# A change to a kernel

A Trainium2 kernel in raw Bass. Each change is traced through the code before it is run; then its result is given, and at the end why.

## The inputs

From the reference program:

~~~python
kernel_name = 'mk_vit_tower_d1_tok_img2048_r4_05d85d'
~~~

The reference program's inputs, by name, type and shape:

~~~text
x: float32 [32, 64, 64, 2]
L0_tok_A: float32 [64, 64, 64, 2]
L0_tok_B: float32 [64, 64, 2]
L0_tok_log_dt: float32 [64, 1]
L0_attn_wq: float32 [512, 512]
L0_attn_wk: float32 [512, 512]
L0_attn_wv: float32 [512, 512]
L0_attn_wo: float32 [512, 512]
L0_attn_fq1_w: float32 [32, 32]
L0_attn_fq1_b: float32 [32]
L0_attn_fq2_w: float32 [32, 32]
L0_attn_fq2_b: float32 [32]
L0_attn_fk1_w: float32 [32, 32]
L0_attn_fk1_b: float32 [32]
L0_attn_fk2_w: float32 [32, 32]
L0_attn_fk2_b: float32 [32]
L0_attn_norm_w: float32 [32]
L0_ffn_gate_w: float32 [512, 32]
L0_ffn_w_gate: float32 [32, 512, 192]
L0_ffn_w_up: float32 [32, 512, 192]
L0_ffn_w_down: float32 [32, 192, 512]
~~~

## The kernel

This version passes the check below. Parts that the changes do not touch are left out, as marked.

~~~python
import concourse.bass as bass
from concourse import mybir
from contextlib import ExitStack
def s4_attention_moe_tower(
    nc: bass.Bass,
    a_rows: bass.AP,
    a_cols: bass.AP,
    b_col: bass.AP,
    c_col: bass.AP,
    log_dt: bass.AP,
    wq_t: bass.AP,
    wk_t: bass.AP,
    wv_t: bass.AP,
    wo_t: bass.AP,
    feat_t: bass.AP,
    feat_b: bass.AP,
    norm_w: bass.AP,
    gate_w: bass.AP,
    w_in: bass.AP,
    w_down: bass.AP,
    out: bass.AP,
):
# ... lines 23 to 25 left out
    ALU = mybir.AluOpType
    ACT = mybir.ActivationFunctionType
    AX = mybir.AxisListType.X
    ds = bass.ds
    HEADS, NST, CH, L = 64, 64, 32, 512
    T, D = CH * HEADS, L
    KC = D // 128
    DK, NH = 32, 16
    CHUNK = HEADS
    HPC = 128 // DK
    E, TOPK = 32, 8
    CAP = 2 * (T * TOPK // E)
    SUBS, HPS = 4, 4
    HPI = SUBS * HPS
    K_TURNS = HEADS // HPI
    TPG = 4
    GT = TPG * 128
    GROUPS = T // GT
    INTER = 192
    GU = 2 * INTER
    WROW = KC * GU + D
    WSLOT = WROW + D
    WSLOTS = 4
    TPE = CAP // 128
    COLS = E * TPE
    NB = 8
    TILES = -(-(T * TOPK // 128 + E - 1) // NB) * NB
    XROW = D + E
    EPS = 1e-5
    SCALE = float(DK) ** -0.5
    ctx = ExitStack()
    with ctx:
        def sb(name, shape, dt=fp32):
            return ctx.enter_context(nc.sbuf_tensor(name, shape, dt))
        def sem(name):
            return ctx.enter_context(nc.semaphore(name))
        def sems(name, n):
            return [sem(f"{name}{i}") for i in range(n)]
        psum = [ctx.enter_context(nc.psum_tensor(f"bank{i}", [128, 512], fp32)) for i in range(8)]
        h0_dram = nc.dram_tensor("h0_dram", [CH, HEADS, KC, 128], fp32, kind="Internal").ap()
        h0_tok = h0_dram.rearrange("c h b l -> (c h) (b l)")
        x_dram = nc.dram_tensor("x_dram", [T + 128, XROW], fp32, kind="Internal").ap()
        slot_dram = nc.dram_tensor("slot_dram", [128 * COLS, 1], i32, kind="Internal").ap()
# ... lines 69 to 73 left out
        head_mean = sb("head_mean", [128, 128])
        woT = sb("woT", [128, KC, D])
        gwT = sb("gwT", [128, KC, E])
        blk = sb("blk", [128, 4, 128])
        fb = sb("fb", [128, 4])
        fbs = sb("fbs", [128, 1])
# ... lines 80 to 86 left out
        bcol = sb("bcol", [128, HEADS])
        carry = sb("carry", [128, E])
        epsc = sb("epsc", [128, 1])
        spare = sb("spare", [128, 2])
        zrow = sb("zrow", [128, XROW])
        e8 = sb("e8", [128, TPG, E], i32)
        tok = sb("tok", [128, TPG], i32)
# ... lines 94 to 111 left out
        until_i = sb("until_i", [1, E], i32)
        wts_sb = sb("wts_sb", [128, WSLOTS * WSLOT])
        idxc = [sb(f"idxc{i}", [128, 1], u32) for i in range(NB)]
        REGION = 27 * 1024 + 128
        region = sb("region", [128, REGION])
        used = [0]
        def carve(*shape):
            n = 1
            for s in shape:
                n *= s
            a = region[:, used[0]:used[0] + n]
            used[0] += n
            assert used[0] <= REGION, used[0]
            names = "abcd"[:len(shape)]
            if len(shape) == 1:
                return a
            spec = f"p ({' '.join(names)}) -> p {' '.join(names)}"
            return a.rearrange(spec, **{k: v for k, v in zip(names[1:], shape[1:])})
        RX = carve(HPI, 256)
        TY = carve(HPI, 256)
# ... lines 132 to 138 left out
        used[0] = 0
        xn = carve(TPG, D)
        xT = carve(KC, GT)
        qb = carve(KC, GT)
        kb = carve(KC, GT)
        vb = carve(TPG, D)
        at_f1 = used[0]
        f1 = carve(2, GT)
        at_sT = used[0]
        sT = carve(TPG, HPC, KC, CHUNK)
        at_sq = used[0]
        sq = carve(2, GT)
        rt = carve(2, GT)
        end_sq = used[0]
        oT = carve(2, 2, KC, 128)
        end_oT = used[0]
        used[0] = at_f1
        ob = carve(2, GT)
        used[0] = at_sT
        xT2 = carve(KC, GT)
        used[0] = at_sq
        xn2 = carve(TPG, D)
        assert used[0] == end_sq
        used[0] = end_oT
        wqT = carve(KC, D)
        wkT = carve(KC, D)
        wvT = carve(KC, D)
        bst = carve(TPG, 6)
# ... lines 167 to 188 left out
        used[0] = 0
# ... lines 190 to 214 left out
        a_own = sem("a_own")
# ... lines 216 to 218 left out
        a_sq = sem("a_sq")
        a_on = sem("a_on")
# ... lines 221 to 223 left out
        a_xst = sem("a_xst")
# ... lines 225 to 245 left out
        NKR = 7
        Y1 = KR0 + NKR
        FIN = Y1 + 3
        LEVELS = FIN + 1
        SQUARES = [lv for lv in range(Y1) if lv != PL]
        TURNED = range(Y1 - 1)
# ... lines 252 to 256 left out
        def numbered(steps):
            return {step: n + 1 for n, step in enumerate(steps)}
        M_EV = numbered([(kind, lv) for kind, lv, u in k_order if u == 0])
        R_EV = [("x", -1)]
# ... lines 261 to 263 left out
        R_EV = numbered(R_EV + [("x", FIN)])
        T_EV = []
# ... lines 266 to 268 left out
        T_EV = numbered(T_EV + [("y", Y1 + i) for i in range(3)])
        NM_EV, NR_EV, NT_EV = len(M_EV), len(R_EV), len(T_EV)
        C_W2 = 3 * HPC + 2
        T_DVE = 14
        def gathered(t, u):
            return 16 * (t // NB + 1) if isinstance(t, int) else (16 // NB) * (t - u) + 16
        def heads_of(u):
            return range(u * HPS, (u + 1) * HPS)
        def sub(u):
            return slice(u * HPS, (u + 1) * HPS)
        PAIRS = TPG // 2
        last_products = [f"P.{j}" for j in range(1, TPG)]
        experts_in = [f"T2.{k}" for k in range(KC)] + ["LG"]
        def s_units(j):
            return [f"S.{j}.{i}" for i in range(HPC)]
        def attention_units(before):
            units = [f"T1.{k}" for k in range(KC)] + ["Q.0"]
            units += last_products if before else []
            units += ["Q.1", "Q.2", "Q.3", "K.0", "K.1", "K.2"]
            units += experts_in if before else []
            units += ["K.3"]
            for m in range(KC):
                units += [f"FQ1.{m}", f"FQ2.{m}", f"FK1.{m}", f"FK2.{m}"]
            units += ["V.0", "V.1"]
            units += ["POS"] if before else []
            units += ["V.2", "V.3"]
            units += s_units(0) + s_units(1) + s_units(2) + ["O.0.0", "O.0.1"] + s_units(3)
            units += ["N.0.0", "N.0.1", "O.1.0", "O.1.1", "P.0", "N.1.0", "N.1.1"]
            return units
        class Part:
            def __init__(self, units, before, group):
                self.units, self.before, self.group = units, before, group
                self.at, self.uses = {}, [0] * 8
                for n, name in enumerate(units):
                    self.at[name] = (n % 8, self.uses[n % 8])
                    self.uses[n % 8] += 1
            def count(self, name, g):
                b, c = self.at[name]
                return b, (g - self.group) * self.uses[b] + self.before[b] + c
            def after(self, runs):
                return [x + runs * y for x, y in zip(self.before, self.uses)]
        a_first = Part(attention_units(False), [0] * 8, 0)
        a_group = Part(attention_units(True), a_first.after(1), 1)
        a_last = Part(last_products + experts_in + ["POS"], a_group.after(GROUPS - 1), GROUPS)
        @block.sync
        def _(sp):
            sp.dma_start(dtb[:, :], log_dt[0, :].partition_broadcast(128)).then_inc(c_in, 16)
            sp.dma_start(bcol[:, :], b_col).then_inc(c_in, 16)
            def load_expert(e, slot):
                at = slot * WSLOT
                src = w_in[e] if isinstance(e, int) else w_in[ds(e, 1)].rearrange("a p n -> (a p) n")
                low = w_down[e] if isinstance(e, int) else w_down[ds(e, 1)].rearrange("a p n -> (a p) n")
                sp.dma_start(wts_sb[:, at:at + WROW], src).then_inc(f_win, 16)
                sp.dma_start(wts_sb[0:64, at + WROW:at + WSLOT], low).then_inc(f_win, 16)
            def load_turn(t):
                hs = ds(t * HPI, HPI) if not isinstance(t, int) else slice(t * HPI, (t + 1) * HPI)
                sp.dma_start(st_rlo, a_rows[:, hs, :]).then_inc(k_in, 16)
                sp.dma_start(st_rhi[0:64], a_rows[64:128, hs, :]).then_inc(k_in, 16)
                sp.dma_start(st_rhi[64:128], a_rows[0:64, hs, :]).then_inc(k_in, 16)
                sp.dma_start(st_tlo, a_cols[:, hs, :]).then_inc(k_in, 16)
                sp.dma_start(st_thi[0:64], a_cols[64:128, hs, :]).then_inc(k_in, 16)
                sp.dma_start(st_thi[64:128], a_cols[0:64, hs, :]).then_inc(k_in, 16)
                sp.dma_start(st_c, c_col[:, hs, :]).then_inc(k_in, 16)
            def store_turn(t):
                for u in range(SUBS):
                    sp.wait_ge(k_r[u], t * NR_EV + NR_EV)
                hs = ds(t * HPI, HPI) if not isinstance(t, int) else slice(t * HPI, (t + 1) * HPI)
                for b in range(KC):
                    sp.dma_start(h0_dram[:, hs, b, :], k_rows[32 * b:32 * b + 32]).then_inc(k_out, 16)
# ... lines 338 to 343 left out
            for i in range(HPC):
                r = slice(DK * i, DK * (i + 1))
                sp.dma_start(blk[r, :, r], feat_t).then_inc(c_w2, 16)
                sp.dma_start(fb[r, :], feat_b).then_inc(c_w2, 16)
                sp.dma_start(nwc[r, :], norm_w).then_inc(c_w2, 16)
            sp.dma_start(woT[:, :, :], wo_t).then_inc(c_w2, 16)
# ... lines 350 to 393 left out
            def link(ins):
                own[0] += 1
                ins.then_inc(c_poolx, 1)
                pool.wait_ge(c_poolx, own[0])
# ... lines 398 to 405 left out
            def first_t(it):
                pool.wait_ge(k_in, 112 * it + 112)
                for u in range(SUBS):
                    pool.wait_ge(k_mm[u], it * NM_EV + 1)
                    def dts(x, n):
                        return x[:, ds(it * HPI + u * HPS, HPS)].unsqueeze(2).to_broadcast([128, HPS, n])
                    pool.tensor_tensor(TY[:, sub(u), 0:64], st_tlo[:, sub(u), :], dts(hdn, NST), ALU.mult)
                    pool.tensor_tensor(TY[:, sub(u), 64:128], st_thi[:, sub(u), :], dts(hd, NST), ALU.mult)
                    pool.tensor_tensor(TY[:, sub(u), 128:160], st_c[:, sub(u), :], dts(hdn, CH), ALU.mult)\
                        .then_inc(k_ti[u], 1)
# ... lines 416 to 458 left out
            def gather(t, u):
                col = pool.value_load(step_i[1:2, ds(t, 1)], min_val=0, max_val=COLS)
                pool.tensor_copy(idxc[u][:, :], slots[:, ds(col, 1)].bitcast(u32)).then_inc(f_idx, 1)
                pool.wait_ge(f_idx, 1)
                pool.sem_inc(f_idx, -1)
                pool.indirect_dma_start(
                    out=xg[u], out_offset=None, in_=x_dram,
                    in_offset=bass.IndirectOffsetOnAxis(ap=idxc[u][:, 0:1], axis=0)).then_inc(f_xg[u], 16)
            def add_rows(t, u):
                pool.wait_ge(f_ye, t + 3)
                pool.sem_inc(p_seen, 1)
                pool.indirect_dma_start(
                    out=out, out_offset=bass.IndirectOffsetOnAxis(ap=idxc[u][:, 0:1], axis=0),
                    in_=ysb[u % 2], in_offset=None, compute_op=ALU.add).then_inc(f_scat, 16)
            def added(t):
                pool.wait_ge(f_scat, 16 * t + 16)
                pool.sem_inc(f_done, 1)
            for t in range(NB - 1):
                gather(t, t)
            def step(t, u):
                add_rows(t, u)
                if not isinstance(t, int) or t + NB - 1 < TILES:
                    gather(t + NB - 1, (u + NB - 1) % NB)
                added(t)
# ... lines 483 to 488 left out
        def _(pe):
# ... lines 490 to 536 left out
            def attention(part, g):
                def bank(name):
                    b, n = part.count(name, g)
                    pe.wait_ge(a_free[b], n + 1)
                    return psum[b]
                def filled(ins, name):
                    ins.then_inc(a_full[part.at[name][0]], 1)
                def taken(name):
                    b, n = part.count(name, g)
                    pe.wait_ge(a_free[b], n + 2)
                def all_taken(names):
                    for name in {part.at[name][0]: name for name in names}.values():
                        taken(name)
                for name in part.units:
# ... lines 551 to 563 left out
                    elif kind in ("Q", "K"):
                        m = ix[0]
                        wt = wqT if kind == "Q" else wkT
                        for k in range(KC):
                            if kind == "Q" and m == 0:
                                taken(f"T1.{k}")
                            last = pe.matmul(ps[:, :], wt[:, k, m * 128:(m + 1) * 128], xT[:, k, :],
                                             start=(k == 0), stop=(k == KC - 1))
                    elif kind == "V":
                        j = ix[0]
# ... lines 574 to 576 left out
                    elif kind in ("FQ1", "FQ2", "FK1", "FK2"):
                        m = ix[0]
                        src = qb if kind[1] == "Q" else kb
                        if kind[2] == "1":
                            taken(f"{kind[1]}.{m}")
                        f = (0 if kind[1] == "Q" else 2) + int(kind[2]) - 1
                        last = pe.matmul(ps[:, :], blk[:, f, :], src[:, m, :], start=True, stop=True)
                    elif kind == "S":
                        j, i = ix
                        r = slice(DK * i, DK * i + DK)
# ... lines 587 to 593 left out
                                                 kb[r, m, c], qb[r, m, c], start=True, stop=True,
                                                 tile_position=(DK * i, q * CHUNK))
                    elif kind == "O":
                        pair, q = ix
                        rows = slice(q * CHUNK, (q + 1) * CHUNK)
                        for jj in range(2):
                            j = 2 * pair + jj
                            all_taken([f"V.{j}"] + s_units(j))
                            pe.sem_inc(pe_seen, 1)
                            for m in range(KC):
                                c = (jj * KC + m) * CHUNK
                                for i in range(HPC):
                                    h = HPC * m + i
                                    last = pe.matmul(ps[DK * i:DK * (i + 1), c:c + CHUNK],
                                                     vb[rows, j, h * DK:(h + 1) * DK], sT[rows, j, i, m, :],
                                                     start=True, stop=True, tile_position=(q * CHUNK, DK * i))
                    elif kind == "N":
                        n = 2 * ix[0] + ix[1]
                        pe.wait_ge(a_sq, 2 * PAIRS * g + n + 1)
                        last = pe.matmul(ps[:, :], head_mean[:, :], sq[:, ix[1], :], start=True, stop=True)
                    elif kind == "P":
                        j = ix[0]
                        if j == 0:
                            pe.wait_ge(a_on, 2 * PAIRS * g + 2)
                        else:
                            pe.wait_ge(a_on, 2 * PAIRS * (g - 1) + 2 * (j // 2) + 2)
                        for k in range(KC):
                            last = pe.matmul(ps[:, :], oT[:, j // 2, j % 2, k, :], woT[:, k, :],
                                             start=(k == 0), stop=(k == KC - 1))
                    elif kind == "LG":
                        for j in range(TPG):
# ... lines 625 to 642 left out
            pe.wait_ge(t_dve, 1)
            pe.matmul(psum[0][0:E, 0:128], carry[:, :], ones[:, :], start=True, stop=True).then_inc(t_pe, 1)
            pe.wait_ge(t_dve, 3)
            pe.matmul(psum[1][:, 0:2 * E], ntc[:, :], ui[:, :, :].rearrange("p a b -> p (a b)"),
                      start=True, stop=True).then_inc(t_pe, 1)
            pe.wait_ge(t_dve, 10)
            pe.transpose(psum[2][0:2, 0:128], step_t[:, 0, :], ident[:, :])
            pe.transpose(psum[2][0:2, 128:256], step_t[:, 1, :], ident[:, :]).then_inc(t_pe, 1)
            for x in (f_xtf, f_gu, f_htf, f_y):
                pe.sem_inc(x, 2)
            pe.wait_ge(t_dve, T_DVE)
            def turn_inputs(t, u):
                pe.wait_ge(f_xg[u], gathered(t, u))
                pe.wait_ge(f_xt, t + 1)
                ps = psum[u % 2]
                for k in range(KC):
                    last = pe.transpose(ps[:, k * 128:(k + 1) * 128], xg[u][:, k * 128:(k + 1) * 128], ident[:, :])
                last.then_inc(f_xtf, 1)
            def expert_of(t):
                e = pe.value_load(step_i[0:1, ds(t, 1)], min_val=0, max_val=E - 1)
                return e, weights_of(t)
            def weights_of(t):
                return pe.value_load(woff_i[0:1, ds(t, 1)], min_val=0, max_val=(WSLOTS - 1) * WSLOT)
            def gate_up(t, u, e, at):
                pe.wait_ge(f_win, 32 * e + 32)
                pe.wait_ge(f_xt, t + 3)
                pe.wait_ge(f_h, t + 1)
                ps = psum[2 + u % 2]
                for k in range(KC):
                    last = pe.matmul(ps[:, 0:GU], xgT[u % 2][:, k, :], wts_sb[:, ds(at + k * GU, GU)],
                                     start=(k == 0), stop=(k == KC - 1))
                last.then_inc(f_gu, 1)
            def turn_products(t, u):
                pe.wait_ge(f_h, t + 3)
                pe.wait_ge(f_ht, t + 1)
                ps = psum[4 + u % 2]
                pe.transpose(ps[:, 0:128], hg[u % 2][:, 0:128], ident[:, :])
                pe.transpose(ps[0:64, 128:256], hg[u % 2][:, 128:192], ident[:, :]).then_inc(f_htf, 1)
            def down(t, u, at):
                pe.wait_ge(f_ht, t + 3)
                pe.wait_ge(f_ye, t + 1)
                ps = psum[6 + u % 2]
                pe.matmul(ps[:, :], hT[u % 2][:, 0, :], wts_sb[:, ds(at + KC * GU, D)], start=True, stop=False)
                pe.matmul(ps[:, :], hT[u % 2][0:64, 1, :], wts_sb[0:64, ds(at + WROW, D)], start=False, stop=True)\
                    .then_inc(f_y, 1)
# ... lines 688 to 714 left out
        def _(act):
            act.wait_ge(c_in, 32)
            act.activation(hd[:, :], dtb[:, :], ACT.Exp).then_inc(c_exp, 1)
            with act.Fori(0, K_TURNS) as it:
                for n in range(FIN * SUBS + 2):
                    lv, u = (n - 2) // SUBS, (n - 2) % SUBS
                    if n >= 2 and lv in TURNED:
                        beta = psum[2 * u + 1][:, :].rearrange("p (q n) -> p q n", q=HPS)
                        act.wait_ge(k_mm[u], it * NM_EV + M_EV["tr", lv] + 1)
                        act.activation(TY[:, sub(u), 0:128], beta[:, :, :], ACT.Copy).then_inc(k_t[u], 1)
                    lv, u = n // SUBS, n % SUBS
                    if lv in SQUARES:
# ... lines 727 to 729 left out
                    elif Y1 <= lv < FIN:
                        beta = psum[2 * u + 1][:, :].rearrange("p (q n) -> p q n", q=HPS)
                        c = 128 + CH * (lv - Y1 + 1)
                        act.wait_ge(k_mm[u], it * NM_EV + M_EV["mm", lv] + 1)
                        act.activation(TY[:, sub(u), c:c + CH], beta[:, :, 0:CH], ACT.Copy).then_inc(k_t[u], 1)
            def root(x, var, std, n):
                act.wait_ge(var, n)
                act.activation(x, x, ACT.Sqrt, bias=epsc[:, 0:1]).then_inc(std, 1)
            def attention(part, g, has_next):
                def full(name):
                    b, n = part.count(name, g)
                    act.wait_ge(a_full[b], n + 1)
                    return psum[b]
                def taken(name):
                    b, n = part.count(name, g)
                    act.wait_ge(a_free[b], n + 2)
                def free(ins, name):
                    ins.then_inc(a_free[part.at[name][0]], 1)
                for name in part.units:
                    kind, *ix = name.split(".")
                    ix = [int(x) for x in ix]
                    if kind in ("T1", "T2"):
                        if name == "T2.0":
                            root(rstd2, a_var2, a_std2, g)
                        if kind == "T1" or ix[0] % 2 == 0:
                            dst = xT if kind == "T1" else xT2
                            free(act.activation(dst[:, ix[0], :], full(name)[:, :], ACT.Copy), name)
                    elif kind in ("Q", "K", "V"):
                        dst = {"Q": qb, "K": kb, "V": vb}[kind]
                        free(act.activation(dst[:, ix[0], :], full(name)[:, :], ACT.Copy), name)
                        if name == f"K.{KC - 1}" and has_next:
                            root(rstd, a_var, a_std, g + 2)
                    elif kind in ("FQ1", "FK1"):
                        m = ix[0]
                        if m >= 1:
                            taken(f"FQ2.{m - 1}" if kind == "FQ1" else f"FK2.{m - 1}")
                        if kind == "FQ1":
                            last = act.activation(f1[:, 0, :], full(name)[:, :], ACT.Identity, bias=fbs[:, 0:1],
                                                  scale=SCALE)
                        else:
                            last = act.activation(f1[:, 1, :], full(name)[:, :], ACT.Identity, bias=fb[:, 2:3])
                        free(last, name)
                    elif kind == "O":
                        if name == "O.0.0":
                            act.wait_ge(a_xst, 16 * g + 16)
                        if ix[0]:
                            act.wait_ge(a_on, 2 * PAIRS * g + ix[1] + 1)
                        act.activation(sq[:, ix[1], :], full(name)[:, :], ACT.Square).then_inc(a_sq, 1)
                        free(act.activation(ob[:, ix[1], :], psum[part.at[name][0]][:, :], ACT.Copy), name)
                    elif kind == "N":
                        free(act.activation(rt[:, ix[1], :], full(name)[:, :], ACT.Sqrt, bias=epsc[:, 0:1]), name)
                    elif kind == "LG":
                        taken(name)
                        act.activation(ex, lg, ACT.Exp).then_inc(a_ex, 1)
# ... lines 784 to 791 left out
            def inputs_out(t, u):
                act.wait_ge(f_xtf, t + 3)
                act.wait_ge(f_gu, t + 1)
                act.activation(xgT[u % 2], psum[u % 2][:, :].rearrange("p (a b) -> p a b", a=KC), ACT.Copy)\
                    .then_inc(f_xt, 1)
            def silu(t, u):
                act.wait_ge(f_gu, t + 3)
                act.wait_ge(f_h, t + 1)
                act.activation(sg[u % 2], psum[2 + u % 2][:, 0:INTER], ACT.Silu).then_inc(f_sg, 1)
            inputs_out(0, 0)
            with act.Fori(0, TILES // NB - 1) as it:
# ... lines 803 to 810 left out
        def _(dve):
            dve.wait_ge(c_exp, 1)
            dve.wait_ge(c_pool, 1)
            dve.tensor_scalar(hd[:, :], hd[:, :], 0.5, None, ALU.mult).then_inc(c_dve, 1)
            dve.wait_ge(c_dve, 1)
            dve.tensor_scalar(hds[:, :], hd[:, :], sgn[:, 0:1], None, ALU.mult).then_inc(c_dve, 1)
            dve.tensor_scalar(hdn[:, :], hd[:, :], sgn[:, 0:1], -1.0, ALU.mult, ALU.mult).then_inc(c_dve, 1)
            dve.wait_ge(c_dve, 3)
            OWN_K = 2 * SUBS
            with dve.Fori(0, K_TURNS) as it:
                own = [0]
                def link(ins):
                    own[0] += 1
                    ins.then_inc(k_own, 1)
                    dve.wait_ge(k_own, it * OWN_K + own[0])
# ... lines 826 to 828 left out
                    def dts(x, n):
                        return x[:, ds(it * HPI + u * HPS, HPS)].unsqueeze(2).to_broadcast([128, HPS, n])
# ... lines 831 to 838 left out
                for lv in range(LEVELS):
                    if Y1 <= lv < FIN:
                        continue
                    for u in range(SUBS):
                        alpha = psum[2 * u][:, :].rearrange("p (q n) -> p q n", q=HPS)
                        S = sub(u)
# ... lines 845 to 879 left out
            dve.wait_ge(c_w2, 16 * C_W2)
            dve.tensor_scalar(fbs[:, :], fb[:, 0:1], SCALE, None, ALU.mult).then_inc(c_dve, 1)
            for k in range(KC):
                last = dve.tensor_scalar(woT[:, k, :], woT[:, k, :], nwc[:, 0:1], None, ALU.mult)
            last.then_inc(c_dve, 1)
            dve.sem_inc(a_idd, 1)
            def bc(x, n):
                return x.unsqueeze(2).to_broadcast([128, x.shape[1], n])
            def tile_of(g, j):
                if isinstance(g, int):
                    return hid[:, g * TPG + j, :]
                return hid[:, ds(g * TPG + j, 1), :].rearrange("p a d -> p (a d)")
            def attention(part, g, has_next):
                own = [0]
                def link(ins):
                    own[0] += 1
                    ins.then_inc(a_own, 1)
                    dve.wait_ge(a_own, own[0])
                def full(name):
                    b, n = part.count(name, g)
                    dve.wait_ge(a_full[b], n + 1)
                    return psum[b]
                def taken(name):
                    b, n = part.count(name, g)
                    dve.wait_ge(a_free[b], n + 2)
                def free(ins, name):
                    ins.then_inc(a_free[part.at[name][0]], 1)
                def variances(r, var):
                    link(last_stats[0])
                    for j in range(TPG):
                        last = dve.bn_aggr(mv[:, j, :], bst[:, j, :])
                    link(last)
                    dve.tensor_copy(r, mv[:, :, 1:2].rearrange("p a b -> p (a b)")).then_inc(var, 1)
                def normalise(dst, gg, j, r):
                    return dve.tensor_scalar(dst[:, j, :], tile_of(gg, j), mv[:, j, 0:1], r[:, j:j + 1],
                                             ALU.subtract, ALU.mult)
                last_stats = [None]
                def norm_before():
                    for j in range(TPG):
                        last_stats[0] = dve.bn_stats(bst[:, j, :], tile_of(g - 1, j))
                    variances(rstd2, a_var2)
                    dve.wait_ge(a_std2, g)
                    link(dve.reciprocal(rstd2, rstd2))
                    dve.wait_ge(a_xst, 16 * g)
                    dve.memset(spare[:, 0:1], 0.0)
                    for j in range(TPG):
                        last = normalise(xn2, g - 1, j, rstd2)
                    last.then_inc(a_xn2, 1)
                if part is None:
                    dve.wait_ge(a_h, 16)
                    for j in range(TPG):
                        last_stats[0] = dve.bn_stats(bst[:, j, :], tile_of(0, j))
                    variances(rstd, a_var)
                    dve.wait_ge(a_std, 1)
                    link(dve.reciprocal(rstd, rstd))
# ... lines 935 to 940 left out
                for name in part.units:
                    kind, *ix = name.split(".")
                    ix = [int(x) for x in ix]
                    if kind == "T2":
                        if ix[0] % 2:
                            free(dve.tensor_copy(xT2[:, ix[0], :], full(name)[:, :]), name)
                    elif kind == "K" and nxt is not None:
                        if ix[0] == 0:
                            dve.wait_ge(a_h, 16 * g + 32)
                            dve.memset(spare[:, 1:2], 0.0)
                        last_stats[0] = dve.bn_stats(bst[:, ix[0], :], tile_of(nxt, ix[0]))
                        if ix[0] == KC - 1:
                            variances(rstd, a_var)
                    elif kind in ("FQ2", "FK2"):
                        m = ix[0]
                        taken(f"{kind[:2]}1.{m}")
                        dst, x, bias = (qb, 0, 1) if kind == "FQ2" else (kb, 1, 3)
                        free(dve.scalar_tensor_tensor(dst[:, m, :], full(name)[:, :], fb[:, bias:bias + 1], f1[:, x, :],
                                                      ALU.add, ALU.mult), name)
                        if name == "FQ2.0" and nxt is not None:
                            dve.wait_ge(a_std, g + 2)
                            link(dve.reciprocal(rstd, rstd))
                        if kind == "FK2" and nxt is not None:
                            last = normalise(xn, nxt, m, rstd)
                            if m == TPG - 1:
                                last.then_inc(a_xn, 1)
# ... lines 967 to 969 left out
                                               full(name)[:, 0:KC * CHUNK].rearrange("p (a b) -> p a b", a=KC),
                                               mask[:, :].unsqueeze(1).to_broadcast([128, KC, CHUNK]), ALU.mult), name)
                    elif kind == "N":
                        pair, q = ix
                        taken(f"O.{pair}.{q}")
                        taken(name)
                        link(dve.reciprocal(rt[:, q, :], rt[:, q, :]))
                        dve.tensor_tensor(
                            oT[:, pair, :, :, q * CHUNK:(q + 1) * CHUNK],
                            ob[:, q, :].rearrange("p (a b c) -> p a b c", a=2, b=KC),
                            rt[:, q, :].rearrange("p (a b c) -> p a b c", a=2, b=KC), ALU.mult).then_inc(a_on, 1)
                    elif kind == "P":
                        tile = tile_of(g - 1 if ix[0] else g, ix[0])
                        free(dve.tensor_tensor(tile, full(name)[:, :], tile, ALU.add), name)
                        if ix[0] == TPG - 1:
                            taken(name)
                            norm_before()
                    elif kind == "LG":
                        ps = full(name)[:, 0:TPG * E].rearrange("p (a b) -> p a b", b=E)
                        link(dve.tensor_reduce(mx, ps, AX, ALU.max))
# ... lines 990 to 1000 left out
                        link(last)
                        dve.tensor_scalar(sel, pr2, 0.0, None, ALU.is_lt).then_inc(a_sel, 1)
                        dve.wait_ge(a_sel, g)
                        link(dve.tensor_tensor(pm, pr, sel, ALU.mult))
# ... lines 1005 to 1035 left out
            def listed(ins):
                n[0] += 1
                ins.then_inc(t_dve, 1)
                dve.wait_ge(t_dve, n[0])
# ... lines 1040 to 1069 left out
            def results_out(t, u):
                dve.wait_ge(f_y, t + 3)
                dve.wait_ge(f_done, t + 1)
                dve.tensor_copy(ysb[u % 2], psum[6 + u % 2][:, :]).then_inc(f_ye, 1)
            def products_out(t, u):
                dve.wait_ge(f_htf, t + 3)
                dve.wait_ge(f_y, t + 1)
                dve.tensor_copy(hT[u % 2][:, 0, :], psum[4 + u % 2][:, 0:128])
                dve.tensor_copy(hT[u % 2][0:64, 1, :], psum[4 + u % 2][0:64, 128:256]).then_inc(f_ht, 1)
            def products(t, u):
                e = dve.value_load(step_i[0:1, ds(t, 1)], min_val=0, max_val=E - 1)
                dve.wait_ge(f_xg[u], gathered(t, u))
                dve.wait_ge(f_htf, t + 1)
                dve.wait_ge(f_sg, t + 3)
                dve.scalar_tensor_tensor(hg[u % 2], psum[2 + u % 2][:, INTER:GU], xg[u][:, ds(e + D, 1)],
                                         sg[u % 2], ALU.mult, ALU.mult).then_inc(f_h, 1)
            def step(t, u):
                known = isinstance(t, int)
                if not known or 0 <= t - 2:
                    results_out(t - 2, (u - 2) % NB)
                if not known or 0 <= t - 1 < TILES:
                    products_out(t - 1, (u - 1) % NB)
                if not known or t < TILES:
                    products(t, u)
# ... lines 1094 to 1100 left out
_NAMES = ["a_rows", "a_cols", "b_col", "c_col", "log_dt", "wq_t", "wk_t", "wv_t", "wo_t", "feat_t", "feat_b",
          "norm_w", "gate_w", "w_in", "w_down"]
def kernel(**inputs):
# ... lines 1104 to 1108 left out
    A, B, X = x["L0_tok_A"], x["L0_tok_B"], x["x"]
    def chunks(w):
        return w.reshape(4, 128, w.shape[1]).transpose(1, 0, 2)
# ... lines 1112 to 1132 left out
    for name in _NAMES:
        a = np.ascontiguousarray(host[name])
        arrays[f"in_{name}"] = a
        args.append(nc.dram_tensor(f"in_{name}", a.shape, mb.dt.from_np(a.dtype), kind="ExternalInput").ap())
    out = nc.dram_tensor("out_0", [2048 + 128, 512], mb.dt.from_np(np.dtype("float32")), kind="ExternalOutput").ap()
# ... lines 1138 to 1141 left out
~~~

## The check

Each version is built for the chip and then run in the instruction-level simulator with its race detector on. The run must end, and the outputs must be finite and agree with the reference within bounds. A version can fail by a data race, a semaphore race, a deadlock, NaN or inf, wrong values, a read of memory that it has not written, or a refusal by the build. The simulator fills memory that was never written with NaN and refuses most reads of bytes that still belong to an earlier tile.

## Change 1, to the kernel above

~~~diff
--- before.py
+++ after.py
@@ -38,7 +38,7 @@
     SUBS, HPS = 4, 4
     HPI = SUBS * HPS
     K_TURNS = HEADS // HPI
-    TPG = 4
+    TPG = 2
     GT = TPG * 128
     GROUPS = T // GT
     INTER = 192
@@ -87,7 +87,7 @@
         bcol = sb("bcol", [128, HEADS])
         carry = sb("carry", [128, E])
         epsc = sb("epsc", [128, 1])
-        spare = sb("spare", [128, 2])
+        spare = sb("spare", [128, 3])
         zrow = sb("zrow", [128, XROW])
         e8 = sb("e8", [128, TPG, E], i32)
         tok = sb("tok", [128, TPG], i32)
@@ -112,7 +112,7 @@
         until_i = sb("until_i", [1, E], i32)
         wts_sb = sb("wts_sb", [128, WSLOTS * WSLOT])
         idxc = [sb(f"idxc{i}", [128, 1], u32) for i in range(NB)]
-        REGION = 27 * 1024 + 128
+        REGION = 26 * 1024
         region = sb("region", [128, REGION])
         used = [0]
         def carve(*shape):
@@ -142,24 +142,14 @@
         qb = carve(KC, GT)
         kb = carve(KC, GT)
         vb = carve(TPG, D)
-        at_f1 = used[0]
         f1 = carve(2, GT)
-        at_sT = used[0]
         sT = carve(TPG, HPC, KC, CHUNK)
-        at_sq = used[0]
-        sq = carve(2, GT)
-        rt = carve(2, GT)
-        end_sq = used[0]
-        oT = carve(2, 2, KC, 128)
-        end_oT = used[0]
-        used[0] = at_f1
-        ob = carve(2, GT)
-        used[0] = at_sT
+        sq = carve(2, TPG * KC * CHUNK)
+        rt = carve(2, TPG * KC * CHUNK)
+        ob = carve(2, TPG * KC * CHUNK)
+        oT = carve(TPG, KC, 128)
+        xn2 = carve(TPG, D)
         xT2 = carve(KC, GT)
-        used[0] = at_sq
-        xn2 = carve(TPG, D)
-        assert used[0] == end_sq
-        used[0] = end_oT
         wqT = carve(KC, D)
         wkT = carve(KC, D)
         wvT = carve(KC, D)
@@ -276,24 +266,24 @@
             return range(u * HPS, (u + 1) * HPS)
         def sub(u):
             return slice(u * HPS, (u + 1) * HPS)
-        PAIRS = TPG // 2
-        last_products = [f"P.{j}" for j in range(1, TPG)]
+        norm_o = ["N.0", "N.1"]
+        products_o = [f"P.{j}" for j in range(TPG)]
         experts_in = [f"T2.{k}" for k in range(KC)] + ["LG"]
         def s_units(j):
             return [f"S.{j}.{i}" for i in range(HPC)]
         def attention_units(before):
-            units = [f"T1.{k}" for k in range(KC)] + ["Q.0"]
-            units += last_products if before else []
-            units += ["Q.1", "Q.2", "Q.3", "K.0", "K.1", "K.2"]
+            units = [f"T1.{k}" for k in range(KC)]
+            units += norm_o if before else []
+            units += ["Q.0", "Q.1", "Q.2"]
+            units += products_o if before else []
+            units += ["Q.3", "K.0", "K.1", "K.2"]
             units += experts_in if before else []
             units += ["K.3"]
             for m in range(KC):
                 units += [f"FQ1.{m}", f"FQ2.{m}", f"FK1.{m}", f"FK2.{m}"]
-            units += ["V.0", "V.1"]
+            units += ["V.0"]
             units += ["POS"] if before else []
-            units += ["V.2", "V.3"]
-            units += s_units(0) + s_units(1) + s_units(2) + ["O.0.0", "O.0.1"] + s_units(3)
-            units += ["N.0.0", "N.0.1", "O.1.0", "O.1.1", "P.0", "N.1.0", "N.1.1"]
+            units += ["V.1"] + s_units(0) + s_units(1) + ["O.0", "O.1"]
             return units
         class Part:
             def __init__(self, units, before, group):
@@ -309,7 +299,7 @@
                 return [x + runs * y for x, y in zip(self.before, self.uses)]
         a_first = Part(attention_units(False), [0] * 8, 0)
         a_group = Part(attention_units(True), a_first.after(1), 1)
-        a_last = Part(last_products + experts_in + ["POS"], a_group.after(GROUPS - 1), GROUPS)
+        a_last = Part(norm_o + products_o + experts_in + ["POS"], a_group.after(GROUPS - 1), GROUPS)
         @block.sync
         def _(sp):
             sp.dma_start(dtb[:, :], log_dt[0, :].partition_broadcast(128)).then_inc(c_in, 16)
@@ -567,7 +557,7 @@
                         for k in range(KC):
                             if kind == "Q" and m == 0:
                                 taken(f"T1.{k}")
-                            last = pe.matmul(ps[:, :], wt[:, k, m * 128:(m + 1) * 128], xT[:, k, :],
+                            last = pe.matmul(ps[:, 0:GT], wt[:, k, m * 128:(m + 1) * 128], xT[:, k, :],
                                              start=(k == 0), stop=(k == KC - 1))
                     elif kind == "V":
                         j = ix[0]
@@ -580,7 +570,7 @@
                         if kind[2] == "1":
                             taken(f"{kind[1]}.{m}")
                         f = (0 if kind[1] == "Q" else 2) + int(kind[2]) - 1
-                        last = pe.matmul(ps[:, :], blk[:, f, :], src[:, m, :], start=True, stop=True)
+                        last = pe.matmul(ps[:, 0:GT], blk[:, f, :], src[:, m, :], start=True, stop=True)
                     elif kind == "S":
                         j, i = ix
                         r = slice(DK * i, DK * i + DK)
@@ -594,31 +584,26 @@
                                                  kb[r, m, c], qb[r, m, c], start=True, stop=True,
                                                  tile_position=(DK * i, q * CHUNK))
                     elif kind == "O":
-                        pair, q = ix
+                        q = ix[0]
                         rows = slice(q * CHUNK, (q + 1) * CHUNK)
-                        for jj in range(2):
-                            j = 2 * pair + jj
+                        for j in range(TPG):
                             all_taken([f"V.{j}"] + s_units(j))
                             pe.sem_inc(pe_seen, 1)
                             for m in range(KC):
-                                c = (jj * KC + m) * CHUNK
+                                c = (j * KC + m) * CHUNK
                                 for i in range(HPC):
                                     h = HPC * m + i
                                     last = pe.matmul(ps[DK * i:DK * (i + 1), c:c + CHUNK],
                                                      vb[rows, j, h * DK:(h + 1) * DK], sT[rows, j, i, m, :],
                                                      start=True, stop=True, tile_position=(q * CHUNK, DK * i))
                     elif kind == "N":
-                        n = 2 * ix[0] + ix[1]
-                        pe.wait_ge(a_sq, 2 * PAIRS * g + n + 1)
-                        last = pe.matmul(ps[:, :], head_mean[:, :], sq[:, ix[1], :], start=True, stop=True)
+                        pe.wait_ge(a_sq, 2 * (g - 1) + ix[0] + 1)
+                        last = pe.matmul(ps[:, :], head_mean[:, :], sq[:, ix[0], :], start=True, stop=True)
                     elif kind == "P":
                         j = ix[0]
-                        if j == 0:
-                            pe.wait_ge(a_on, 2 * PAIRS * g + 2)
-                        else:
-                            pe.wait_ge(a_on, 2 * PAIRS * (g - 1) + 2 * (j // 2) + 2)
+                        pe.wait_ge(a_on, 2 * g)
                         for k in range(KC):
-                            last = pe.matmul(ps[:, :], oT[:, j // 2, j % 2, k, :], woT[:, k, :],
+                            last = pe.matmul(ps[:, :], oT[:, j, k, :], woT[:, k, :],
                                              start=(k == 0), stop=(k == KC - 1))
                     elif kind == "LG":
                         for j in range(TPG):
@@ -753,10 +738,11 @@
                             root(rstd2, a_var2, a_std2, g)
                         if kind == "T1" or ix[0] % 2 == 0:
                             dst = xT if kind == "T1" else xT2
-                            free(act.activation(dst[:, ix[0], :], full(name)[:, :], ACT.Copy), name)
+                            free(act.activation(dst[:, ix[0], :], full(name)[:, 0:GT], ACT.Copy), name)
                     elif kind in ("Q", "K", "V"):
                         dst = {"Q": qb, "K": kb, "V": vb}[kind]
-                        free(act.activation(dst[:, ix[0], :], full(name)[:, :], ACT.Copy), name)
+                        n = D if kind == "V" else GT
+                        free(act.activation(dst[:, ix[0], :], full(name)[:, 0:n], ACT.Copy), name)
                         if name == f"K.{KC - 1}" and has_next:
                             root(rstd, a_var, a_std, g + 2)
                     elif kind in ("FQ1", "FK1"):
@@ -764,20 +750,17 @@
                         if m >= 1:
                             taken(f"FQ2.{m - 1}" if kind == "FQ1" else f"FK2.{m - 1}")
                         if kind == "FQ1":
-                            last = act.activation(f1[:, 0, :], full(name)[:, :], ACT.Identity, bias=fbs[:, 0:1],
+                            last = act.activation(f1[:, 0, :], full(name)[:, 0:GT], ACT.Identity, bias=fbs[:, 0:1],
                                                   scale=SCALE)
                         else:
-                            last = act.activation(f1[:, 1, :], full(name)[:, :], ACT.Identity, bias=fb[:, 2:3])
+                            last = act.activation(f1[:, 1, :], full(name)[:, 0:GT], ACT.Identity, bias=fb[:, 2:3])
                         free(last, name)
                     elif kind == "O":
-                        if name == "O.0.0":
-                            act.wait_ge(a_xst, 16 * g + 16)
-                        if ix[0]:
-                            act.wait_ge(a_on, 2 * PAIRS * g + ix[1] + 1)
-                        act.activation(sq[:, ix[1], :], full(name)[:, :], ACT.Square).then_inc(a_sq, 1)
-                        free(act.activation(ob[:, ix[1], :], psum[part.at[name][0]][:, :], ACT.Copy), name)
+                        q = ix[0]
+                        act.activation(sq[:, q, :], full(name)[:, :], ACT.Square).then_inc(a_sq, 1)
+                        free(act.activation(ob[:, q, :], psum[part.at[name][0]][:, :], ACT.Copy), name)
                     elif kind == "N":
-                        free(act.activation(rt[:, ix[1], :], full(name)[:, :], ACT.Sqrt, bias=epsc[:, 0:1]), name)
+                        free(act.activation(rt[:, ix[0], :], full(name)[:, :], ACT.Sqrt, bias=epsc[:, 0:1]), name)
                     elif kind == "LG":
                         taken(name)
                         act.activation(ex, lg, ACT.Exp).then_inc(a_ex, 1)
@@ -905,7 +888,6 @@
                 def free(ins, name):
                     ins.then_inc(a_free[part.at[name][0]], 1)
                 def variances(r, var):
-                    link(last_stats[0])
                     for j in range(TPG):
                         last = dve.bn_aggr(mv[:, j, :], bst[:, j, :])
                     link(last)
@@ -913,10 +895,10 @@
                 def normalise(dst, gg, j, r):
                     return dve.tensor_scalar(dst[:, j, :], tile_of(gg, j), mv[:, j, 0:1], r[:, j:j + 1],
                                              ALU.subtract, ALU.mult)
-                last_stats = [None]
                 def norm_before():
                     for j in range(TPG):
-                        last_stats[0] = dve.bn_stats(bst[:, j, :], tile_of(g - 1, j))
+                        last = dve.bn_stats(bst[:, j, :], tile_of(g - 1, j))
+                    link(last)
                     variances(rstd2, a_var2)
                     dve.wait_ge(a_std2, g)
                     link(dve.reciprocal(rstd2, rstd2))
@@ -928,7 +910,8 @@
                 if part is None:
                     dve.wait_ge(a_h, 16)
                     for j in range(TPG):
-                        last_stats[0] = dve.bn_stats(bst[:, j, :], tile_of(0, j))
+                        last = dve.bn_stats(bst[:, j, :], tile_of(0, j))
+                    link(last)
                     variances(rstd, a_var)
                     dve.wait_ge(a_std, 1)
                     link(dve.reciprocal(rstd, rstd))
@@ -943,24 +926,27 @@
                     ix = [int(x) for x in ix]
                     if kind == "T2":
                         if ix[0] % 2:
-                            free(dve.tensor_copy(xT2[:, ix[0], :], full(name)[:, :]), name)
+                            free(dve.tensor_copy(xT2[:, ix[0], :], full(name)[:, 0:GT]), name)
                     elif kind == "K" and nxt is not None:
                         if ix[0] == 0:
                             dve.wait_ge(a_h, 16 * g + 32)
                             dve.memset(spare[:, 1:2], 0.0)
-                        last_stats[0] = dve.bn_stats(bst[:, ix[0], :], tile_of(nxt, ix[0]))
+                        if ix[0] < TPG:
+                            last = dve.bn_stats(bst[:, ix[0], :], tile_of(nxt, ix[0]))
+                            if ix[0] == TPG - 1:
+                                link(last)
                         if ix[0] == KC - 1:
                             variances(rstd, a_var)
                     elif kind in ("FQ2", "FK2"):
                         m = ix[0]
                         taken(f"{kind[:2]}1.{m}")
                         dst, x, bias = (qb, 0, 1) if kind == "FQ2" else (kb, 1, 3)
-                        free(dve.scalar_tensor_tensor(dst[:, m, :], full(name)[:, :], fb[:, bias:bias + 1], f1[:, x, :],
+                        free(dve.scalar_tensor_tensor(dst[:, m, :], full(name)[:, 0:GT], fb[:, bias:bias + 1], f1[:, x, :],
                                                       ALU.add, ALU.mult), name)
                         if name == "FQ2.0" and nxt is not None:
                             dve.wait_ge(a_std, g + 2)
                             link(dve.reciprocal(rstd, rstd))
-                        if kind == "FK2" and nxt is not None:
+                        if kind == "FK2" and nxt is not None and m < TPG:
                             last = normalise(xn, nxt, m, rstd)
                             if m == TPG - 1:
                                 last.then_inc(a_xn, 1)
@@ -970,19 +956,19 @@
                                                full(name)[:, 0:KC * CHUNK].rearrange("p (a b) -> p a b", a=KC),
                                                mask[:, :].unsqueeze(1).to_broadcast([128, KC, CHUNK]), ALU.mult), name)
                     elif kind == "N":
-                        pair, q = ix
-                        taken(f"O.{pair}.{q}")
+                        q = ix[0]
                         taken(name)
                         link(dve.reciprocal(rt[:, q, :], rt[:, q, :]))
                         dve.tensor_tensor(
-                            oT[:, pair, :, :, q * CHUNK:(q + 1) * CHUNK],
-                            ob[:, q, :].rearrange("p (a b c) -> p a b c", a=2, b=KC),
-                            rt[:, q, :].rearrange("p (a b c) -> p a b c", a=2, b=KC), ALU.mult).then_inc(a_on, 1)
+                            oT[:, :, :, q * CHUNK:(q + 1) * CHUNK],
+                            ob[:, q, :].rearrange("p (a b c) -> p a b c", a=TPG, b=KC),
+                            rt[:, q, :].rearrange("p (a b c) -> p a b c", a=TPG, b=KC), ALU.mult).then_inc(a_on, 1)
                     elif kind == "P":
-                        tile = tile_of(g - 1 if ix[0] else g, ix[0])
+                        tile = tile_of(g - 1, ix[0])
                         free(dve.tensor_tensor(tile, full(name)[:, :], tile, ALU.add), name)
                         if ix[0] == TPG - 1:
                             taken(name)
+                            dve.memset(spare[:, 2:3], 0.0)
                             norm_before()
                     elif kind == "LG":
                         ps = full(name)[:, 0:TPG * E].rearrange("p (a b) -> p a b", b=E)
~~~

### Trace

1. The diff in order.
- `TPG` 4 to 2: GT=256, GROUPS=8.
- `spare` gains a column.
- `REGION` 27776 to 26624.
- The region layout loses its aliases (ob on f1, xT2 on sT, xn2 on sq/rt). `oT` becomes [TPG,KC,128].
- The unit list moves N and all P into the next part. `a_last` gains N.0, N.1, P.0.
- PE Q/K/F outputs narrow to 256 columns. O loops j over both tiles, N waits `a_sq`, P waits `a_on`.
- ACT reads narrow. O loses its `a_xst` and `a_on` waits.
- DVE moves the bn_stats link, guards K and FK2 by TPG, N loses `taken(O)`, P uses g-1 and gains a memset.

2. Region sums in elements. xn, xT, qb, kb, vb are 1024 each: 5120. f1 512: 5632. sT 2\*4\*4\*64=2048: 7680. sq, rt, ob 1024 each: 10752. oT, xn2, xT2 1024 each: 13824. wqT, wkT, wvT 2048 each: 19968. bst 12: 19980. The old layout stood at 25624 there, and whatever follows had at most 2152 left, so attention fits 26624. The first carve group is partly left out, and none of the third group's carves is printed. RX and TY take 8192 of the first; the rest cannot be summed.

3. Does the downward move of wqT (19456 to 13824) meet a live phase-1 buffer? The weight loads lie in the left-out `sync` lines. The printed loads (`blk`, `woT`) follow the definitions of `load_turn` and `store_turn`, but the place and waits of the wqT load are not visible. This remains an unseen dependency, not a finding.

4. Unit numbering. `a_first`: T1 0-3, Q 4-7, K 8-11, F 12-27, V 28-29, S 30-37, O 38,39 (banks 6,7). `a_group`: T1 0-3, N 4,5, Q.0-2 6-8, P 9,10, Q.3 11, K.0-2 12-14, T2 15-18, LG 19, K.3 20, F 21-36, V.0 37, POS 38, V.1 39, S 40-47, O 48,49 (banks 0,1). `a_last` has 10 units, N in banks 0,1. `Part` computes counts from these lists for all engines, with 1 first part, 7 middle runs and then `after(GROUPS - 1)`. The counts agree.

5. Every bank use needs exactly one `a_free`. N: ACT frees after Sqrt, DVE does not. P: DVE frees. O: ACT frees on the ob copy. Even T2 is freed by ACT, odd by DVE. Nothing is doubled or missing among printed units.

6. `a_sq`: O of group g makes values 2g+1 and 2g+2. N in part g+1 waits 2g+q+1: 1 and 2 at g=1, 15 and 16 at g=8. `a_on`: DVE N raises it twice per part, and P waits `2 * g`: 2 at g=1, 16 at g=8. Both are met.

7. DVE N reads `ob[:, q, :]` without `taken(O)`. Is the ob copy complete? Middle parts: O.0 was in bank 0; PE's T1.0 takes bank 0 only after that free, then comes PE N.0, ACT Sqrt and DVE `taken(name)`. From `a_first`, O.0 is in bank 6, first retaken by Q.0 after N.0, so that chain is missing. There the order is ACT's own: ob copy, T1 copies, N Sqrt, and the Sqrt's `a_free` is what DVE awaits. The Trainium skill page on PSUM states that the ScalarE queue is strict FIFO. The kernel also takes the last instruction's increment as covering earlier ones, as with `last.then_inc(c_dve, 1)` after the woT loop. The dependency is ordered on that basis.

8. ACT O overwrites ob while DVE N of the same part may be reading it: the removed `a_on` wait guarded this. PE P.0 waits `a_on` for 2g, PE O follows P, and ACT waits `full(name)` of O. That chain covers both q, and rt too. In part 0 there is no earlier reader. For sq, PE N raises `a_full`, which ACT awaited at N before reaching O. Ordered.

9. oT: DVE N.0 of part g+1 writes over PE's P reads of part g. DVE waited `full(P.1)` in part g, and MATMULs complete in program order. Ordered.

10. The removed ACT wait `a_xst >= 16g+16` protected xn2 from the aliased sq. xn2 now spans 11776 to 12800, apart from sq. DVE still has `dve.wait_ge(a_xst, 16 * g)` before rewriting xn2. At g=1 it needs 16, as before. The previous T2 reads are behind DVE's waits for T2 and LG. Closed.

11. xT2 at 12800 and sT at 5632 are disjoint. xT2 writers in part g+1 follow LG of part g: ACT has `taken(name)` at LG, DVE `full(name)`. For sT, S masks follow `full(S)`, which PE issues after its earlier O products. f1: ACT at FQ1.0 overwrites what DVE read at FQ2.3 one part earlier. PE O's `all_taken(s_units(j))` waits for DVE's S frees, later in DVE order than FQ2, and ACT then awaited O. Closed.

12. Could the new order deadlock? PE at P.0 needs DVE N, which needs ACT's Sqrt of N, which needs PE N, already issued. DVE `norm_before` waits `a_std2` from ACT at T2.0. ACT reaches it after Q.3, K.0-K.2, whose banks 3,4,5,6 were freed by ACT at T1.3, N.0, N.1, Q.0. PE can issue those four without DVE. ACT does `root` before `full(T2.0)`. In `a_last`, ACT needs only N before the root. No cycle.

13. Statistics. P.1 runs `norm_before` and consumes mv for xn2 before K.0. K.0 and K.1 write bst[0], bst[1]; `link(last)` at K.1; K.3 aggregates. Nothing printed between writes bst. Link waits use `own[0]`, so the new link is counted. mv then serves `normalise(xn, ...)` at FK2.0 and FK2.1, and `a_xn` is raised at m=1. Since m<2, no bst or xn index leaves its extent. `a_var` reaches g+2 as ACT expects.

14. Shapes. ob 2\*4\*64=512 equals one bank of O. c=(j\*4+m)\*64 tops at 448+64=512. The oT slice [128,2,4,64] matches ob and rt rearranged with a=2. P reads oT[:, j, k, :], 128 columns in q order. V keeps n=D=512. The `spare[:, 2:3]` memset lies inside the three columns and is never read.

15. Residual: P.0 and P.1 in part g add to tile g-1, matching the deferred oT. DVE then waits `taken(P.1)` before bn_stats reads the tiles, and P.0's add is the earlier DVE instruction. In part 8 it adds to tiles 14 and 15. Every tile is covered once.

16. `pe_seen`: four per group over eight groups gives 32, equal to the old eight over four. O matmuls in one bank share one row tile, so no row-tile collision is added.

17. Left-out lines (PE T1/T2/V/S/POS, the DVE tail of LG, pool and sync per-group work) depend on TPG. Printed neighbours use TPG, GT and GROUPS throughout (`e8`, `tok`, `tile_of`, LG slice), but those lines cannot be verified.

18. No printed line yields a fault. The riskiest new access is DVE's read of ob at N without `taken(O)`, closed by ACT's order into the Sqrt that DVE awaits through `taken(name)`. The residual risk is the region overlap of step 3 and unseen assumptions of four tiles. The forecast is a pass.

Verdict before the run: it passes the check (chance of passing: 75 in 100).

### Result

The version passed the check.

## Why change 1 passed

A near version failed with a data race:

~~~text
RaceCondition: Single-core race (core 0)
READ(region) without proper synchronization with prior op WRITE(region) which is DVE instruction #687, but this READ is only synchronized with DVE instructions through #686.
Prior Instruction I-5662 : DVE TensorReduce wait:S[a_full3]>=R[DVE_tmp_5611] out=[dt.float32@region_set+19988:[[26624, 128], [1, 2]]] in=[dt.float32@bank3_set:[[512, 128], [32, 2], [1, 32]]] op=AluOpType.max axis=AxisListType.X  update:S[a_own]++1
[cut]
~~~

From that version to this one:

~~~diff
--- before.py
+++ after.py
@@ -889,5 +889,4 @@
                     ins.then_inc(a_free[part.at[name][0]], 1)
                 def variances(r, var):
-                    link(last_stats[0])
                     for j in range(TPG):
                         last = dve.bn_aggr(mv[:, j, :], bst[:, j, :])
@@ -897,8 +896,8 @@
                     return dve.tensor_scalar(dst[:, j, :], tile_of(gg, j), mv[:, j, 0:1], r[:, j:j + 1],
                                              ALU.subtract, ALU.mult)
-                last_stats = [None]
                 def norm_before():
                     for j in range(TPG):
-                        last_stats[0] = dve.bn_stats(bst[:, j, :], tile_of(g - 1, j))
+                        last = dve.bn_stats(bst[:, j, :], tile_of(g - 1, j))
+                    link(last)
                     variances(rstd2, a_var2)
                     dve.wait_ge(a_std2, g)
@@ -912,5 +911,6 @@
                     dve.wait_ge(a_h, 16)
                     for j in range(TPG):
-                        last_stats[0] = dve.bn_stats(bst[:, j, :], tile_of(0, j))
+                        last = dve.bn_stats(bst[:, j, :], tile_of(0, j))
+                    link(last)
                     variances(rstd, a_var)
                     dve.wait_ge(a_std, 1)
@@ -933,5 +933,7 @@
                             dve.memset(spare[:, 1:2], 0.0)
                         if ix[0] < TPG:
-                            last_stats[0] = dve.bn_stats(bst[:, ix[0], :], tile_of(nxt, ix[0]))
+                            last = dve.bn_stats(bst[:, ix[0], :], tile_of(nxt, ix[0]))
+                            if ix[0] == TPG - 1:
+                                link(last)
                         if ix[0] == KC - 1:
                             variances(rstd, a_var)
~~~

The easiest break was where the increment of `a_own` sits. With `TPG = 2` the last `bn_stats` of the next group is at K.1, while `variances(rstd, a_var)` stays at K.3, and in a middle part LG's links come between. The near version called `link(last_stats[0])` inside `variances`: that attaches the increment to the `bn_stats` already emitted at K.1, but numbers it only at K.3.

Counting the printed links of such a part, with `a_own` starting at zero (the reset is left out): N gives 2 and `norm_before` 3 more. LG's `link(dve.tensor_reduce(mx, ps, AX, ALU.max))` therefore waited for 6, which the early `bn_stats` increment could supply before the reduce finished. The message names that `TensorReduce`, its `a_own` update, and a read synchronized only through #686; the reader is cut, likely the next use of `mx`.

Here `if ix[0] == TPG - 1:` followed by `link(last)` numbers K.1's increment 6 at once, and the reduce waits for 7. With `TPG = 4` the last `bn_stats` was at K.3, directly before `variances`, so no link intervened. The deciding rule comes from the code: `own[0]` counts in call order, the semaphore in emitted-instruction order.

On a chip. No chip run of this version is shown, and a pass in the simulator leaves that open.

The trace in hindsight. Step 13 reached the deciding place: `link(last)` at K.1 and "Link waits use `own[0]`, so the new link is counted". It did not name the danger, a late call numbering an early increment across LG; step 18 ranked the `ob` read as riskiest instead.
Step 12 is false at "PE can issue those four without DVE": Q.3 and K.0 to K.2 follow P.0, whose `pe.wait_ge(a_on, 2 * g)` needs DVE's N. DVE finishes N before `norm_before`, so there is still no cycle.
The region sum holds: 19980, plus 4 for `mv` and 2 for each of the two roots, would give the message's 19988, though those carves are left out.
The pass settles, for the simulator, the doubts of steps 3 and 17, which rested on left-out lines.

To carry over. When a loop bound shrinks so that a producer is emitted earlier than the helper that attaches and numbers its increment, check whether other increments of the same counted semaphore now fall between them.
